# A change to a kernel

A Trainium2 kernel in Tile. Each change is traced through the code before it is run; then its result is given, and at the end why.

## The inputs

From the reference program:

~~~python
kernel_name = 'mk_gps_d1_gnn_r16_cd2c35'
~~~

The reference program's inputs, by name, type and shape:

~~~text
x: float32 [625, 1024]
src: int32 [20000]
dst: int32 [20000]
L0_gnn_W_self0: float32 [1024, 1024]
L0_gnn_W_neigh0: float32 [1024, 1024]
L0_gnn_b0: float32 [1024]
L0_gnn_W_self1: float32 [1024, 1024]
L0_gnn_W_neigh1: float32 [1024, 1024]
L0_gnn_b1: float32 [1024]
L0_mix_Wq: float32 [1024, 1024]
L0_mix_Wk: float32 [1024, 1024]
L0_mix_Wv: float32 [1024, 1024]
L0_mix_Wo: float32 [1024, 1024]
L0_mix_bo: float32 [1024]
L0_ffn_router_w: float32 [1024, 8]
L0_ffn_w1: float32 [8, 1024, 1024]
L0_ffn_w2: float32 [8, 1024, 1024]
L0_ffn_shared_gate_up: float32 [1024, 2048]
L0_ffn_shared_down: float32 [1024, 1024]
L0_ffn_shared_gate_w: float32 [1024, 1]
~~~

## The kernel

This version passes the check below. Lines that stand in the diff are not repeated here, as marked.

~~~python
from contextlib import ExitStack
import concourse.bass as bass
import concourse.tile as tile
from concourse import mybir
from concourse.bass import ds
from concourse._compat import with_exitstack
from concourse.masks import make_identity
F32 = mybir.dt.float32
F32R = mybir.dt.float32r
F16 = mybir.dt.float16
BF16 = mybir.dt.bfloat16
I32 = mybir.dt.int32
U32 = mybir.dt.uint32
AF = mybir.ActivationFunctionType
ALU = mybir.AluOpType
AX = mybir.AxisListType
N = 625
T = 125
NT = N // T
NP = N + 1
D = 1024
KT = D // 128
E = 20000
EC = E // T
GC = 32
HW = 313
NE = 8
CAP = 256
OVB = 6
ROWS = NE * CAP + OVB * 128
PARTS = ((0, 314), (314, 312))
EPS = 1e-5
MAGIC = 1.5 * 2.0 ** 23
@with_exitstack
def gps_layer(ctx: ExitStack, tc: tile.TileContext, x, src, dst,
              ws0, wn0, b0, ws1, wn1, b1, wq, wk, wv, wo, bo,
              router_w, w1, w2, sgu, sdown, sgw, out):
    nc = tc.nc
    const = ctx.enter_context(tc.tile_pool(name="const", bufs=1))
    big = ctx.enter_context(tc.tile_pool(name="big", bufs=6))
    wts = ctx.enter_context(tc.tile_pool(name="wts", bufs=3))
    tmp = ctx.enter_context(tc.tile_pool(name="tmp", bufs=3))
    small = ctx.enter_context(tc.tile_pool(name="small", bufs=4))
    psum = ctx.enter_context(tc.tile_pool(name="psum", bufs=8, space=bass.MemoryType.PSUM))
    dram = ctx.enter_context(tc.tile_pool(name="dram", bufs=1, space=bass.MemoryType.DRAM))
    def slot_t(name, dt=F32R):
        t = big.tile([128, KT, NP], dt, name=name, tag="big")
        return t
    def slot_n(name, dt=F32):
        t = big.tile([128, NT, D], dt, name=name, tag="big")
        return t
    def bank(name="ps"):
        return psum.tile([128, 512], F32, name=name, tag="ps")
    def split(srcap, hi, lo):
# ... lines 55 to 61 stand in the diff
        def add(self, ap):
            self.todo.append(ap)
# ... lines 64 to 78 stand in the diff
            lo = wts.tile([128, D], F32R, name="wlo", tag="wlo")
            split(r, hi, lo)
            b = ap.shape[2]
            return (hi.rearrange("p (a b) -> p a b", b=b), lo.rearrange("p (a b) -> p a b", b=b))
    st = Stream(3)
    def cols_ap(w, o):
# ... lines 85 to 90 stand in the diff
    def add_ts(w):
        for half in range(2):
# ... lines 93 to 100 stand in the diff
    add_ts(wn1)
    add_ts(ws1)
    for o in range(KT):
# ... lines 104 to 114 stand in the diff
                c = slice(t * T, (t + 1) * T)
                for k in range(2):
                    kt = 2 * u + k
                    f = first and kt == 0
                    s = last and kt == KT - 1
# ... lines 120 to 127 stand in the diff
                s = last and kt == KT - 1
# ... lines 129 to 134 stand in the diff
    nc.gpsimd.iota(iota, pattern=[[1, N]], base=0, channel_multiplier=0,
                   allow_small_or_imprecise_dtypes=True)
    ones = const.tile([128, 128], F32, name="ones")
    nc.vector.memset(ones, 1.0)
    eps = const.tile([128, 1], F32, name="eps")
    nc.vector.memset(eps, EPS)
    mid = const.tile([128, 1], F32, name="mid")
    nc.vector.memset(mid, -2000.0 / 4096.0)
    edges = const.tile([128, 2, EC], I32, name="edges")
    nc.sync.dma_start(edges[:T, 0, :], src.rearrange("(p c) -> p c", c=EC))
# ... lines 145 to 156 stand in the diff
            nc.vector.bn_stats(stt[:T, h, :], xt[:, h * 512:(h + 1) * 512])
        mv = small.tile([128, 2], F32, name="mv")
        nc.vector.bn_aggr(mv[:T], stt[:T])
        a = small.tile([128, 1], F32, name="lna")
        nc.vector.tensor_scalar(a[:T], mv[:T, 1:2], EPS, None, op0=ALU.add)
        y = small.tile([128, 1], F32, name="lny")
        nc.scalar.activation(y[:T], a[:T], AF.Sqrt)
        nc.vector.reciprocal(y[:T], y[:T])
        z = small.tile([128, 1], F32, name="lnz")
        nc.vector.scalar_tensor_tensor(z[:T], y[:T], y[:T, 0:1], a[:T], op0=ALU.mult, op1=ALU.mult)
        nc.vector.tensor_scalar(z[:T], z[:T], -0.5, 1.5, op0=ALU.mult, op1=ALU.add)
        nc.vector.tensor_mul(y[:T], y[:T], z[:T])
        nc.vector.tensor_scalar(yt, xt, mv[:T, 0:1], y[:T, 0:1], op0=ALU.subtract, op1=ALU.mult)
    def to_t(nat, t, hi, lo):
        for g in range(2):
            ps = bank("pst").rearrange("p (a b) -> p a b", b=128)
            for k in range(4):
                kt = 4 * g + k
                nc.tensor.transpose(ps[:, k, :T], nat[:, kt * 128:(kt + 1) * 128], ident[:T, :T])
            split(ps[:, :, :T], hi[:, 4 * g:4 * g + 4, t * T:(t + 1) * T],
                  lo[:, 4 * g:4 * g + 4, t * T:(t + 1) * T])
    def pad(*tiles):
        for t in tiles:
            nc.vector.memset(t[:, :, N:NP].bitcast(F32), 0.0)
    def recip(dsttile, a, scratch):
        nc.vector.reciprocal(dsttile, a)
        nc.vector.scalar_tensor_tensor(scratch, dsttile, -1.0, a, op0=ALU.mult, op1=ALU.mult)
        nc.vector.tensor_scalar(scratch, scratch, 2.0, None, op0=ALU.add)
        nc.vector.tensor_mul(dsttile, dsttile, scratch)
    xnh, xnl = slot_t("xnh"), slot_t("xnl")
    pad(xnh, xnl)
    for t in range(NT):
        xt = tmp.tile([128, D], F32, name="xt", tag="tmp")
        nc.sync.dma_start(xt[:T], x[t * T:(t + 1) * T, :])
        layernorm(xt[:T], xt[:T])
        to_t(xt[:T], t, xnh, xnl)
    at_ctx = ExitStack()
    atp = at_ctx.enter_context(tc.tile_pool(name="atp", bufs=1))
    ath = atp.tile([128, NT, NP], F32R, name="ath")
    atl = atp.tile([128, NT, NP], F32R, name="atl")
# ... lines 197 to 265 stand in the diff
    nc.gpsimd.memset(cbd, 0.0)
    for o in range(KT):
        ps = bank("psc")
        for t in range(NT):
            c = slice(o * 128, (o + 1) * 128)
            nc.tensor.matmul(ps[:, :128], knat[:T, t, c], vnat[:T, t, c], start=t == 0, stop=t == NT - 1)
# ... lines 272 to 296 stand in the diff
            n = min(n, N - c0)
            ps = bank("psa")
            nc.tensor.matmul(ps[:, :n], cbd[:, o, :], qt[:, o, c0:c0 + n], start=True, stop=True)
            split(ps[:, :n], aoh[:, o, c0:c0 + n], aol[:, o, c0:c0 + n])
    bsum = const.tile([128, D], F32, name="bsum", tag="shared")
    btmp = tmp.tile([128, D], F32, name="btmp", tag="tmp")
    nc.gpsimd.dma_start(bsum[:T], b1[None, :].to_broadcast([T, D]))
    nc.gpsimd.dma_start(btmp[:T], bo[None, :].to_broadcast([T, D]))
    nc.gpsimd.tensor_add(bsum[:T], bsum[:T], btmp[:T])
    accd = dram.tile([N, D], F32, name="accd")
    for half in range(2):
        hs = slice(half * 512, (half + 1) * 512)
        accs = [bank("pso") for _ in range(NT)]
        ts_half(aoh, aol, accs)
        for t in range(NT):
            xr = tmp.tile([128, 512], F32, name="xr", tag="tmp")
            nc.gpsimd.dma_start(xr[:T], x[t * T:(t + 1) * T, hs])
            nc.gpsimd.tensor_add(xr[:T], xr[:T], bsum[:T, hs])
            nc.vector.tensor_add(xr[:T], accs[t][:T, :], xr[:T])
            nc.gpsimd.dma_start(accd[t * T:(t + 1) * T, hs], xr[:T])
    xsd = dram.tile([ROWS, D], F32, name="xsd")
    ysd = dram.tile([ROWS, D], F32, name="ysd")
    zt = const.tile([128, 256], F32, name="zt")
    nc.gpsimd.memset(zt, 0.0)
    zrows = [(xsd, r) for r in range(0, ROWS, 256)] + [(ysd, r) for r in range(NE * CAP, ROWS, 256)]
    for buf, r in zrows:
        nc.gpsimd.dma_start(buf[r:r + 256, :].rearrange("(p a) (c d) -> p (a c) d", p=128, d=256),
                            zt[:, None, :].to_broadcast([128, 8, 256]))
    b0n = const.tile([KT, 128], F32, name="b0n")
    nc.gpsimd.dma_start(b0n, b0.rearrange("(k p) -> k p", p=128))
    b0t = const.tile([128, KT], F32, name="b0t")
    psb = bank("psb")
    nc.tensor.transpose(psb[:, :KT], b0n, ident[:KT, :KT])
    nc.vector.tensor_copy(b0t, psb[:, :KT])
    def neighbours(xh, xl, gh, gl):
        for half in range(2):
            hs = slice(half * 512, (half + 1) * 512)
            accs = [bank("psg") for _ in range(NT)]
            ts_half(xh, xl, accs)
            for t in range(NT):
                split(accs[t][:T, :], gh[:T, t, hs], gl[:T, t, hs])
    g0h, g0l = slot_n("g0h", F32R), slot_n("g0l", F32R)
    neighbours(xnh, xnl, g0h, g0l)
    hth, htl = slot_t("hth"), slot_t("htl")
    pad(hth, htl)
    for o in range(KT):
        accs = [bank("psh") for _ in PARTS]
        ws_tile(xnh, xnl, accs, PARTS, last=False)
        fo = slice(o * 128, (o + 1) * 128)
        for (c0, n), ps in zip(PARTS, accs):
            c = slice(c0, c0 + n)
            for s in range(NT):
                nc.tensor.matmul(ps[:, :n], g0h[:T, s, fo], ath[:T, s, c], start=False, stop=False)
                nc.tensor.matmul(ps[:, :n], g0h[:T, s, fo], atl[:T, s, c], start=False, stop=False)
                nc.tensor.matmul(ps[:, :n], g0l[:T, s, fo], ath[:T, s, c], start=False, stop=s == NT - 1)
            n = min(n, N - c0)
            c = slice(c0, c0 + n)
            hr = tmp.tile([128, 314], F32, name="hr", tag="tmp")
            nc.scalar.activation(hr[:, :n], ps[:, :n], AF.Relu, bias=b0t[:, o:o + 1])
            split(hr[:, :n], hth[:, o, c], htl[:, o, c])
    g1h, g1l = slot_n("g1h", F32R), slot_n("g1l", F32R)
    neighbours(hth, htl, g1h, g1l)
    x2 = slot_n("x2")
    for half in range(2):
        hs = slice(half * 512, (half + 1) * 512)
        accs = [bank("psx") for _ in range(NT)]
        ts_half(hth, htl, accs, last=False)
        for t in range(NT):
            c = slice(t * T, (t + 1) * T)
            ps = accs[t][:T, :]
            for s in range(NT):
                nc.tensor.matmul(ps, ath[:T, s, c], g1h[:T, s, hs], start=False, stop=False)
                nc.tensor.matmul(ps, atl[:T, s, c], g1h[:T, s, hs], start=False, stop=False)
                nc.tensor.matmul(ps, ath[:T, s, c], g1l[:T, s, hs], start=False, stop=s == NT - 1)
            nc.gpsimd.dma_start(x2[:T, t, hs], accd[c, hs])
            nc.vector.tensor_add(x2[:T, t, hs], ps, x2[:T, t, hs])
    at_ctx.close()
    xfh, xfl = slot_t("xfh"), slot_t("xfl")
    pad(xfh, xfl)
    late = ctx.enter_context(tc.tile_pool(name="late", bufs=1))
    rwf = late.tile([128, KT, 10], F32, name="rwf")
    nc.gpsimd.memset(rwf, 0.0)
    nc.gpsimd.dma_start(rwf[:, :, 0:NE], router_w.rearrange("(k p) e -> p k e", p=128))
    nc.gpsimd.dma_start(rwf[:, :, NE:NE + 1], sgw.rearrange("(k p) e -> p k e", p=128))
# ... lines 381 to 398 stand in the diff
    e256 = late.tile([128, NE], F32, name="e256")
    nc.vector.tensor_scalar(e256, it8, float(CAP), None, op0=ALU.mult)
    onesb = late.tile([128, 128], BF16, name="onesb")
    nc.vector.memset(onesb, 1.0)
    before = late.tile([128, 128], BF16, name="before")
    jp = late.tile([128, 128], F32, name="jp")
    nc.gpsimd.iota(jp, pattern=[[1, 128]], base=0, channel_multiplier=-1,
                   allow_small_or_imprecise_dtypes=True)
    nc.vector.tensor_scalar(before, jp, 0.0, None, op0=ALU.is_gt)
    def rt(name, *shape, dt=F32):
        return late.tile([128, *shape], dt, name=name)
    bc = lambda ap, n: ap[:, :, None].to_broadcast([T, NT, n])
    b8 = lambda ap: ap[:, None, :].to_broadcast([T, NT, NE])
    lg = rt("lg", NT, 10)
    nc.vector.tensor_copy(lg[:T], psr[:T])
    pm, pq, pscr = rt("pm", NT), rt("pq", NT), rt("pscr", NT)
    prob = rt("prob", NT, NE)
    nc.vector.reduce_max(pm[:T], lg[:T, :, :NE], axis=AX.X)
    nc.vector.tensor_tensor(prob[:T], lg[:T, :, :NE], bc(pm[:T], NE), op=ALU.subtract)
    nc.scalar.activation(prob[:T], prob[:T], AF.Exp)
    nc.vector.reduce_sum(pm[:T], prob[:T], axis=AX.X)
    recip(pq[:T], pm[:T], pscr[:T])
    nc.vector.tensor_tensor(prob[:T], prob[:T], bc(pq[:T], NE), op=ALU.mult)
    sg = rt("sg", NT)
    nc.scalar.activation(sg[:T], lg[:T, :, NE], AF.Sigmoid)
    top = rt("top", NT, 8)
    topi = rt("topi", NT, 8, dt=U32)
    for t in range(NT):
        nc.vector.max(top[:T, t, :], prob[:T, t, :])
        nc.vector.max_index(topi[:T, t, :], top[:T, t, :], prob[:T, t, :])
    tif = rt("tif", NT, 2)
    nc.vector.tensor_copy(tif[:T], topi[:T, :, 0:2])
    oh = [rt(f"oh{k}", NT, NE) for k in range(2)]
    for k in range(2):
        nc.vector.tensor_tensor(oh[k][:T], b8(it8[:T]), bc(tif[:T, :, k], NE), op=ALU.is_equal)
    hot = rt("hot", NT, NE, dt=BF16)
    nc.vector.tensor_add(hot[:T], oh[0][:T], oh[1][:T])
    psn = bank("psn").rearrange("p (t e) -> p t e", e=NE)
    for t in range(NT + 1):
        for s in range(min(t, NT)):
            nc.tensor.matmul(psn[:, t, :] if t == NT else psn[:T, t, :],
                             onesb[:T, :] if t == NT else onesb[:T, :T], hot[:T, s, :],
                             start=s == 0, stop=t == NT and s == NT - 1)
        if t < NT:
            nc.tensor.matmul(psn[:T, t, :], before[:T, :T], hot[:T, t, :], start=t == 0, stop=True)
    rk = rt("rk", NT + 1, NE)
    nc.vector.tensor_copy(rk[:T], psn[:T, :NT + 1, :])
    cnt = rk[:T, NT, :]
    ovn, ovt = rt("ovn", NE), rt("ovt", NE)
    nc.vector.tensor_scalar(ovn[:T], cnt, float(CAP), None, op0=ALU.is_gt)
    for m in range(1, 3):
        nc.vector.scalar_tensor_tensor(ovn[:T], cnt, float(CAP + 128 * m), ovn[:T], op0=ALU.is_gt, op1=ALU.add)
    ovb = rt("ovb", NE + 1)
    nc.vector.memset(ovb, 0.0)
    for e in range(NE):
        nc.vector.tensor_add(ovb[:T, e + 1:e + 2], ovb[:T, e:e + 1], ovn[:T, e:e + 1])
    nc.vector.tensor_scalar(ovt[:T], ovb[:T, :NE], 128.0, float(NE * CAP - CAP), op0=ALU.mult, op1=ALU.add)
    nc.vector.tensor_sub(ovt[:T], ovt[:T], e256[:T])
    sm, sl = rt("sm", NT, NE), rt("sl", NT, NE)
    nc.vector.tensor_scalar(sm[:T], rk[:T, :NT, :], float(CAP), None, op0=ALU.is_ge)
    nc.vector.tensor_tensor(sm[:T], sm[:T], b8(ovt[:T]), op=ALU.mult)
    nc.vector.tensor_add(sm[:T], sm[:T], rk[:T, :NT, :])
    nc.vector.tensor_tensor(sm[:T], sm[:T], b8(e256[:T]), op=ALU.add)
    slot = [rt(f"slot{k}", NT, dt=I32) for k in range(2)]
    slf = rt("slf", NT)
    for k in range(2):
        nc.vector.tensor_mul(sl[:T], sm[:T], oh[k][:T])
        nc.vector.reduce_sum(slf[:T], sl[:T], axis=AX.X)
        nc.vector.tensor_copy(slot[k][:T], slf[:T])
    oe, oi = rt("oe", OVB), rt("oi", OVB + 1, dt=I32)
    for j in range(OVB):
        nc.vector.tensor_scalar(ovn[:1], ovb[:1, 1:], float(j), None, op0=ALU.is_le)
        nc.vector.reduce_sum(oe[:1, j:j + 1], ovn[:1], axis=AX.X)
    nc.vector.tensor_scalar(oi[:1, :OVB], oe[:1], float(NE - 1), None, op0=ALU.min)
    nc.vector.tensor_copy(oi[:1, OVB:], ovb[:1, NE:])
    for t in range(NT):
# ... lines 475 to 518 stand in the diff
            for u in range(4):
                wh, wl = nxt()
                for b in range(blocks):
                    c = slice(b * 128, (b + 1) * 128)
                    for k in range(2):
                        kt = 2 * u + k
                        nc.tensor.matmul(accs[b], he[:, 0, kt, c], wh[:, k, :], start=kt == 0, stop=False)
                        nc.tensor.matmul(accs[b], he[:, 0, kt, c], wl[:, k, :], start=False, stop=False)
                        nc.tensor.matmul(accs[b], he[:, 1, kt, c], wh[:, k, :], start=False, stop=kt == KT - 1)
            for b in range(blocks):
# ... lines 529 to 554 stand in the diff
            nc.gpsimd.indirect_dma_start(
                out=ys[k][:T, t, :], out_offset=None, in_=ysd[:, :],
                in_offset=bass.IndirectOffsetOnAxis(ap=slot[k][:T, t:t + 1], axis=0))
    for half in range(2):
        hs = slice(half * 512, (half + 1) * 512)
        accs = [bank("psz") for _ in range(NT)]
        ts_half(sth, stl, accs)
        for t in range(NT):
            o = x2[:T, t, hs]
            for k in range(2):
                nc.vector.scalar_tensor_tensor(o, ys[k][:T, t, hs], top[:T, t, k:k + 1], o, op0=ALU.mult, op1=ALU.add)
            nc.vector.scalar_tensor_tensor(o, accs[t][:T, :], sg[:T, t:t + 1], o, op0=ALU.mult, op1=ALU.add)
            nc.sync.dma_start(out[t * T:(t + 1) * T, hs], o)
_INS = ['x', 'src', 'dst', 'L0_gnn_W_self0', 'L0_gnn_W_neigh0', 'L0_gnn_b0', 'L0_gnn_W_self1',
        'L0_gnn_W_neigh1', 'L0_gnn_b1', 'L0_mix_Wq', 'L0_mix_Wk', 'L0_mix_Wv', 'L0_mix_Wo', 'L0_mix_bo',
        'L0_ffn_router_w', 'L0_ffn_w1', 'L0_ffn_w2', 'L0_ffn_shared_gate_up', 'L0_ffn_shared_down',
        'L0_ffn_shared_gate_w']
_OUTS = [((N, D), 'float32')]
def kernel(**inputs):
    import numpy as _np
    import concourse.bacc as _bacc
    import concourse.tile as _tile
    from concourse import mybir as _mybir
    from concourse.bass_utils import run_bass_kernel_spmd as _run
    nc = _bacc.Bacc("TRN2", target_bir_lowering=False, num_devices=1)
    arrays, args = {}, []
    for name in _INS:
        a = _np.ascontiguousarray(inputs[name])
        arrays[f"in_{name}_dram"] = a
        args.append(nc.dram_tensor(f"in_{name}_dram", a.shape, _mybir.dt.from_np(a.dtype), kind="ExternalInput").ap())
    for i, (shape, dtype) in enumerate(_OUTS):
        dt = _mybir.dt.from_np(_np.dtype(dtype))
        args.append(nc.dram_tensor(f"out_{i}_dram", shape, dt, kind="ExternalOutput").ap())
    with _tile.TileContext(nc) as tc:
        gps_layer(tc, *args)
    r = _run(nc, [arrays], core_ids=[0])
    got = tuple(r.results[0][f"out_{i}_dram"] for i in range(len(_OUTS)))
    return got[0]
~~~

## The check

Each version is built for the chip and then run in the instruction-level simulator with its race detector on. The run must end, and the outputs must be finite and agree with the reference within bounds. A version can fail by a data race, a semaphore race, a deadlock, NaN or inf, wrong values, a read of memory that it has not written, or a refusal by the build. The simulator fills memory that was never written with NaN and refuses most reads of bytes that still belong to an earlier tile. Tile gives a tile its slot at its first write; tiles of one tag take their slots in the order in which the code first writes them, while other ready work may be reordered; a deadlock over slots is found when the kernel is built.

## Change 1, to the kernel above

~~~diff
--- before.py
+++ after.py
@@ -55,7 +55,8 @@
         nc.scalar.copy(hi, srcap)
         nc.vector.tensor_sub(lo, srcap, hi.bitcast(F32))
     class Stream:
-        def __init__(self, ahead):
+        def __init__(self, ahead, pool=wts, tag="wraw", pair=None):
+            self.pool, self.tag, self.pair, self.ready = pool, tag, pair, []
             self.todo, self.loaded, self.ahead, self.raw = [], 0, ahead, {}
             self.used = 0
             self.stop = None
@@ -64,19 +65,24 @@
         def load(self, upto):
             while self.loaded < min(upto, len(self.todo), self.stop or upto):
                 ap = self.todo[self.loaded]
-                r = wts.tile([128, D], F32, name="wraw", tag="wraw")
+                r = self.pool.tile([128, D], F32, name="wraw", tag=self.tag)
                 v = r.rearrange("p (a b) -> p a b", b=ap.shape[2])
                 nc.sync.dma_start(v, ap)
                 self.raw[self.loaded] = r
                 self.loaded += 1
         def next(self):
+            if self.ready:
+                return self.ready.pop(0)
             i = self.used
             self.used += 1
-            self.load(i + self.ahead)
+            self.load(max(i + self.ahead, i + 1))
             ap = self.todo[i]
             r = self.raw.pop(i)
-            hi = wts.tile([128, D], F32R, name="whi", tag="whi")
-            lo = wts.tile([128, D], F32R, name="wlo", tag="wlo")
+            if self.pair is not None:
+                hi, lo = self.pair[:, i % 2, 0, :], self.pair[:, i % 2, 1, :]
+            else:
+                hi = wts.tile([128, D], F32R, name="whi", tag="whi")
+                lo = wts.tile([128, D], F32R, name="wlo", tag="wlo")
             split(r, hi, lo)
             b = ap.shape[2]
             return (hi.rearrange("p (a b) -> p a b", b=b), lo.rearrange("p (a b) -> p a b", b=b))
@@ -85,6 +91,9 @@
         return w.rearrange("(k p) n -> p k n", p=128)[:, :, o * 128:(o + 1) * 128]
     def rows_ap(w, half, u):
         return w.rearrange("(k p) n -> p k n", p=128)[:, 2 * u:2 * u + 2, half * 512:(half + 1) * 512]
+    def pair_aps(w):
+        v = w.rearrange("(k p) n -> p k n", p=128)
+        return [v[:, 4 * g:4 * g + 4, q * 256:(q + 1) * 256] for q in range(4) for g in range(2)]
     def add_ws(w, base=0):
         for o in range(KT):
             st.add(cols_ap(w, base + o))
@@ -93,8 +102,8 @@
             for u in range(4):
                 st.add(rows_ap(w, half, u))
     add_ws(wk)
+    add_ts(wq)
     add_ts(wv)
-    add_ts(wq)
     add_ts(wo)
     add_ts(wn0)
     add_ws(ws0)
@@ -104,11 +113,12 @@
         st.add(cols_ap(sgu, o))
         st.add(cols_ap(sgu, KT + o))
     for e in range(NE):
-        add_ws(w1[e])
+        for a in pair_aps(w1[e]):
+            st.add(a)
         add_ts(w2[e])
     st.stop = len(st.todo)
     add_ts(sdown)
-    def ts_half(xh, xl, accs, first=True, last=True):
+    def ts_half(xh, xl, accs, first=True, last=True, step=None):
         for u in range(4):
             wh, wl = st.next()
             for t in range(NT):
@@ -120,8 +130,10 @@
                     nc.tensor.matmul(accs[t][:T, :], xh[:, kt, c], wh[:, k, :], start=f, stop=False)
                     nc.tensor.matmul(accs[t][:T, :], xh[:, kt, c], wl[:, k, :], start=False, stop=False)
                     nc.tensor.matmul(accs[t][:T, :], xl[:, kt, c], wh[:, k, :], start=False, stop=s)
-    def ws_tile(xh, xl, accs, parts, last=True):
-        wh, wl = st.next()
+            if step:
+                step(u)
+    def ws_tile(xh, xl, accs, parts, last=True, w=None, step=None):
+        wh, wl = w or st.next()
         for kt in range(KT):
             for (c0, n), ps in zip(parts, accs):
                 c = slice(c0, c0 + n)
@@ -129,6 +141,8 @@
                 nc.tensor.matmul(ps[:, :n], wh[:, kt, :], xh[:, kt, c], start=kt == 0, stop=False)
                 nc.tensor.matmul(ps[:, :n], wh[:, kt, :], xl[:, kt, c], start=False, stop=False)
                 nc.tensor.matmul(ps[:, :n], wl[:, kt, :], xh[:, kt, c], start=False, stop=s)
+            if step:
+                step()
     ident = const.tile([128, 128], F32, name="ident")
     make_identity(nc, ident)
     iota = const.tile([128, N], F16, name="iota")
@@ -145,12 +159,12 @@
     nc.sync.dma_start(edges[:T, 1, :], dst.rearrange("(p c) -> p c", c=EC))
     srcf = const.tile([128, EC], F32, name="srcf")
     dstf = const.tile([128, EC], F32, name="dstf")
-    dval = const.tile([128, EC], F32, name="dval")
+    sval = const.tile([128, EC], F32, name="sval")
     nc.vector.tensor_copy(srcf[:T], edges[:T, 0, :])
     nc.vector.tensor_copy(dstf[:T], edges[:T, 1, :])
-    nc.vector.tensor_scalar(dval[:T], dstf[:T], float(HW), None, op0=ALU.is_ge)
-    nc.vector.scalar_tensor_tensor(dstf[:T], dval[:T], -float(HW), dstf[:T], op0=ALU.mult, op1=ALU.add)
-    nc.vector.tensor_scalar(dval[:T], dval[:T], 4095.0, 1.0, op0=ALU.mult, op1=ALU.add)
+    nc.vector.tensor_scalar(sval[:T], srcf[:T], float(HW), None, op0=ALU.is_ge)
+    nc.vector.scalar_tensor_tensor(srcf[:T], sval[:T], -float(HW), srcf[:T], op0=ALU.mult, op1=ALU.add)
+    nc.vector.tensor_scalar(sval[:T], sval[:T], 4095.0, 1.0, op0=ALU.mult, op1=ALU.add)
     def layernorm(xt, yt):
         stt = small.tile([128, 2, 6], F32, name="bnst")
         for h in range(2):
@@ -197,69 +211,118 @@
     araw = slot_n("araw")
     NH = 10
     hotb = big.tile([128, NH, N + HW], F16, name="hotb", tag="big")
-    for g in range(EC // GC):
-        pa = [bank("pa") for _ in range(NT)]
-        for c in range(GC):
-            e = g * GC + c
-            ohs, ohd = hotb[:, e % NH, :N], hotb[:, e % NH, N:]
-            nc.vector.tensor_scalar(ohs[:T], iota[:T], srcf[:T, e:e + 1], None, op0=ALU.is_equal)
-            nc.vector.tensor_scalar(ohd[:T], iota[:T, :HW], dstf[:T, e:e + 1], dval[:T, e:e + 1],
-                                    op0=ALU.is_equal, op1=ALU.mult)
-            for s in range(NT):
-                nc.tensor.matmul(pa[s][:T, :HW], ohs[:T, s * T:(s + 1) * T], ohd[:T],
-                                 start=c == 0, stop=c == GC - 1)
-        for s in range(NT):
-            ct = tmp.tile([128, 2, HW], F32, name="ct", tag="tmp")
-            c1, c0 = ct[:T, 0, :], ct[:T, 1, :]
-            nc.scalar.activation(c1, pa[s][:T, :HW], AF.Identity, bias=mid[:T], scale=2.0 ** -12)
-            nc.gpsimd.tensor_scalar(c1, c1, MAGIC, MAGIC, op0=ALU.add, op1=ALU.subtract)
-            a0, a1 = araw[:T, s, :HW], araw[:T, s, HW:NP]
-            if g == 0:
-                nc.vector.scalar_tensor_tensor(a0, c1, -4096.0, pa[s][:T, :HW], op0=ALU.mult, op1=ALU.add)
-                nc.gpsimd.tensor_copy(a1, c1)
-            else:
-                nc.vector.scalar_tensor_tensor(c0, c1, -4096.0, pa[s][:T, :HW], op0=ALU.mult, op1=ALU.add)
-                nc.gpsimd.tensor_add(a0, a0, c0)
-                nc.gpsimd.tensor_add(a1, a1, c1)
-    dinv = tmp.tile([128, NP], F32, name="dinv", tag="tmp")
-    for c0, n in PARTS:
-        ps = bank("psd")
-        for s in range(NT):
-            nc.tensor.matmul(ps[:, :n], ones[:T, :], araw[:T, s, c0:c0 + n], start=s == 0, stop=s == NT - 1)
-        dg = tmp.tile([128, 2, 314], F32, name="dg", tag="tmp")
-        nc.vector.tensor_scalar(dg[:, 0, :n], ps[:, :n], 1.0, None, op0=ALU.max)
-        recip(dinv[:, c0:c0 + n], dg[:, 0, :n], dg[:, 1, :n])
-    for s in range(NT):
-        nc.vector.tensor_mul(araw[:T, s, :NP], araw[:T, s, :NP], dinv[:T])
-        split(araw[:T, s, :NP], ath[:T, s, :], atl[:T, s, :])
+    def count_edges():
+        for g in range(EC // GC):
+            pa = [bank("pa") for _ in range(NT)]
+            for c in range(GC):
+                e = g * GC + c
+                ohd, ohs = hotb[:, e % NH, :N], hotb[:, e % NH, N:]
+                nc.vector.tensor_scalar(ohd[:T], iota[:T], dstf[:T, e:e + 1], None, op0=ALU.is_equal)
+                nc.vector.tensor_scalar(ohs[:T], iota[:T, :HW], srcf[:T, e:e + 1], sval[:T, e:e + 1],
+                                        op0=ALU.is_equal, op1=ALU.mult)
+                for j in range(NT):
+                    nc.tensor.matmul(pa[j][:T, :HW], ohd[:T, j * T:(j + 1) * T], ohs[:T],
+                                     start=c == 0, stop=c == GC - 1)
+                if c < GC - 1:
+                    yield
+            for j in range(NT):
+                ct = tmp.tile([128, 2, HW], F32, name="ct", tag="tmp")
+                c1, c0 = ct[:T, 0, :], ct[:T, 1, :]
+                nc.scalar.activation(c1, pa[j][:T, :HW], AF.Identity, bias=mid[:T], scale=2.0 ** -12)
+                nc.gpsimd.tensor_scalar(c1, c1, MAGIC, MAGIC, op0=ALU.add, op1=ALU.subtract)
+                a0, a1 = araw[:T, j, :HW], araw[:T, j, HW:NP]
+                if g == 0:
+                    nc.vector.scalar_tensor_tensor(a0, c1, -4096.0, pa[j][:T, :HW], op0=ALU.mult, op1=ALU.add)
+                    nc.gpsimd.tensor_copy(a1, c1)
+                else:
+                    nc.vector.scalar_tensor_tensor(c0, c1, -4096.0, pa[j][:T, :HW], op0=ALU.mult, op1=ALU.add)
+                    nc.gpsimd.tensor_add(a0, a0, c0)
+                    nc.gpsimd.tensor_add(a1, a1, c1)
+            yield
+    edge_steps = count_edges()
+    todo = [0.0]
+    def edge_step():
+        todo[0] += EC / 64.0
+        while todo[0] >= 1.0:
+            todo[0] -= 1.0
+            next(edge_steps, None)
     knat = slot_n("knat")
     ksum = const.tile([128, KT], F32, name="ksum")
     krs = const.tile([128, KT], F32, name="krs")
     kscr = const.tile([128, KT], F32, name="kscr")
+    def keys_back(o, ke):
+        for t0, n in ((0, 3), (3, 2)):
+            ps = bank("pskt").rearrange("p (a b) -> p a b", b=128)
+            for t in range(n):
+                nc.tensor.transpose(ps[:T, t, :], ke[:, (t0 + t) * T:(t0 + t + 1) * T], ident)
+            nc.scalar.copy(knat[:T, t0:t0 + n, o * 128:(o + 1) * 128], ps[:T, :n, :])
+    kes = {}
+    kqb = big.tile([128, 8, 640], F32, name="kqb", tag="big")
     for o in range(KT):
         accs = [bank("psk") for _ in PARTS]
-        ws_tile(xnh, xnl, accs, PARTS)
+        ws_tile(xnh, xnl, accs, PARTS, step=edge_step)
         mx = small.tile([128, 4], F32, name="mx")
         for i, (c0, n) in enumerate(PARTS):
             nc.vector.reduce_max(mx[:, i:i + 1], accs[i][:, :min(n, N - c0)], axis=AX.X)
         nc.vector.tensor_scalar(mx[:, 2:3], mx[:, 0:1], mx[:, 1:2], -1.0, op0=ALU.max, op1=ALU.mult)
-        ke = tmp.tile([128, N], F32, name="ke", tag="tmp")
+        kes[o] = ke = kqb[:, o % 3, :N]
         for i, (c0, n) in enumerate(PARTS):
             n = min(n, N - c0)
             nc.scalar.activation(ke[:, c0:c0 + n], accs[i][:, :n], AF.Exp, bias=mx[:, 2:3],
                                  accum_out=mx[:, i:i + 1])
         nc.vector.tensor_add(ksum[:, o:o + 1], mx[:, 0:1], mx[:, 1:2])
-        for t0, n in ((0, 3), (3, 2)):
-            ps = bank("pskt").rearrange("p (a b) -> p a b", b=128)
-            for t in range(n):
-                nc.tensor.transpose(ps[:T, t, :], ke[:, (t0 + t) * T:(t0 + t + 1) * T], ident)
-            nc.vector.tensor_copy(knat[:T, t0:t0 + n, o * 128:(o + 1) * 128], ps[:T, :n, :])
+        if o:
+            keys_back(o - 1, kes[o - 1])
+    for _ in edge_steps:
+        pass
+    def adjacency():
+        for j in range(NT):
+            dg = small.tile([128, 4], F32, name="dg")
+            nc.vector.reduce_sum(dg[:T, 0:1], araw[:T, j, :N], axis=AX.X)
+            nc.vector.tensor_scalar(dg[:T, 1:2], dg[:T, 0:1], 1.0, None, op0=ALU.max)
+            recip(dg[:T, 2:3], dg[:T, 1:2], dg[:T, 3:4])
+            nc.vector.tensor_scalar(araw[:T, j, :N], araw[:T, j, :N], dg[:T, 2:3], None, op0=ALU.mult)
+            for s0, n in ((0, 3), (3, 2)):
+                ps = bank("psat").rearrange("p (a b) -> p a b", b=128)
+                for s in range(n):
+                    nc.tensor.transpose(ps[:T, s, :T], araw[:T, j, (s0 + s) * T:(s0 + s + 1) * T], ident[:T, :T])
+                c = slice(j * T, (j + 1) * T)
+                split(ps[:T, :n, :T], ath[:T, s0:s0 + n, c], atl[:T, s0:s0 + n, c])
+        for a in (ath, atl):
+            nc.vector.memset(a[:T, :, N:NP].bitcast(F32), 0.0)
+    qt = slot_t("qt", F32)
+    def queries_back(half, t, q):
+        qf = q.rearrange("p h d -> p (h d)")
+        pt = bank("psqt").rearrange("p (a b) -> p a b", b=128)
+        for k in range(4):
+            nc.tensor.transpose(pt[:, k, :T], qf[:T, k * 128:(k + 1) * 128], ident[:T, :T])
+        nc.scalar.copy(qt[:, 4 * half:4 * half + 4, t * T:(t + 1) * T], pt[:, :, :T])
+    def queries(half, accs):
+        for t in range(NT):
+            ps = accs[t][:T, :].rearrange("p (h d) -> p h d", d=64)
+            q = kqb[:, 3 + t, :512].rearrange("p (h d) -> p h d", d=64)
+            qm = small.tile([128, 3, 8], F32, name="qm")
+            nc.vector.reduce_max(qm[:T, 0, :], ps, axis=AX.X)
+            nc.vector.tensor_tensor(q[:T], ps, qm[:T, 0, :, None].to_broadcast([T, 8, 64]), op=ALU.subtract)
+            nc.scalar.activation(q[:T], q[:T], AF.Exp)
+            nc.vector.reduce_sum(qm[:T, 0, :], q[:T], axis=AX.X)
+            recip(qm[:T, 1, :], qm[:T, 0, :], qm[:T, 2, :])
+            nc.vector.tensor_tensor(q[:T], q[:T], qm[:T, 1, :, None].to_broadcast([T, 8, 64]), op=ALU.mult)
+            yield half, t, q
+    accs = [bank("psq") for _ in range(NT)]
+    ts_half(xnh, xnl, accs, step=lambda u: keys_back(KT - 1, kes[KT - 1]) if u == 0 else None)
+    back = iter(list(queries(0, accs)))
+    accs = [bank("psq") for _ in range(NT)]
+    ts_half(xnh, xnl, accs, step=lambda u: [queries_back(*a) for a in (next(back, None), next(back, None)) if a])
+    back = iter(list(queries(1, accs)))
+    adjacency()
     vnat = slot_n("vnat")
     for half in range(2):
         accs = [bank("psv") for _ in range(NT)]
-        ts_half(xnh, xnl, accs)
+        ts_half(xnh, xnl, accs, step=lambda u: [queries_back(*a) for a in (next(back, None), next(back, None)) if a])
         for t in range(NT):
-            nc.scalar.copy(vnat[:T, t, half * 512:(half + 1) * 512], accs[t][:T, :])
+            (nc.scalar.copy if t % 2 else nc.vector.tensor_copy)(
+                vnat[:T, t, half * 512:(half + 1) * 512], accs[t][:T, :])
     recip(krs, ksum, kscr)
     nc.vector.tensor_scalar(krs, krs, 0.125, None, op0=ALU.mult)
     cbd = const.tile([128, KT, 128], F32, name="cbd", tag="shared")
@@ -272,25 +335,6 @@
         for h in range(2):
             r = slice(h * 64, (h + 1) * 64)
             nc.vector.tensor_scalar(cbd[r, o, r], ps[r, r], krs[r, o:o + 1], None, op0=ALU.mult)
-    qt = slot_t("qt", F32)
-    for half in range(2):
-        accs = [bank("psq") for _ in range(NT)]
-        ts_half(xnh, xnl, accs)
-        for t in range(NT):
-            ps = accs[t][:T, :].rearrange("p (h d) -> p h d", d=64)
-            q = tmp.tile([128, 8, 64], F32, name="q", tag="tmp")
-            qm = small.tile([128, 3, 8], F32, name="qm")
-            nc.vector.reduce_max(qm[:T, 0, :], ps, axis=AX.X)
-            nc.vector.tensor_tensor(q[:T], ps, qm[:T, 0, :, None].to_broadcast([T, 8, 64]), op=ALU.subtract)
-            nc.scalar.activation(q[:T], q[:T], AF.Exp)
-            nc.vector.reduce_sum(qm[:T, 0, :], q[:T], axis=AX.X)
-            recip(qm[:T, 1, :], qm[:T, 0, :], qm[:T, 2, :])
-            nc.vector.tensor_tensor(q[:T], q[:T], qm[:T, 1, :, None].to_broadcast([T, 8, 64]), op=ALU.mult)
-            qf = q.rearrange("p h d -> p (h d)")
-            pt = bank("psqt").rearrange("p (a b) -> p a b", b=128)
-            for k in range(4):
-                nc.tensor.transpose(pt[:, k, :T], qf[:T, k * 128:(k + 1) * 128], ident[:T, :T])
-            nc.scalar.copy(qt[:, 4 * half:4 * half + 4, t * T:(t + 1) * T], pt[:, :, :T])
     aoh, aol = slot_t("aoh"), slot_t("aol")
     for o in range(KT):
         for c0, n in PARTS:
@@ -381,18 +425,37 @@
     rwh = late.tile([128, KT, 10], F32R, name="rwh")
     rwl = late.tile([128, KT, 10], F32R, name="rwl")
     split(rwf, rwh, rwl)
-    xf = []
+    xfn = slot_n("xfn")
+    sth = stl = None
     psr = bank("psr").rearrange("p (t e) -> p t e", t=NT + 3)[:, :NT, :10]
-    for t in range(NT):
-        xft = late.tile([128, D], F32, name=f"xf{t}")
-        xf.append(xft)
-        layernorm(x2[:T, t, :], xft[:T])
-        to_t(xft[:T], t, xfh, xfl)
+    def logits(t):
         c = slice(t * T, (t + 1) * T)
         for kt in range(KT):
             nc.tensor.matmul(psr[:T, t, :], xfh[:, kt, c], rwh[:, kt, :], start=kt == 0, stop=False)
             nc.tensor.matmul(psr[:T, t, :], xfh[:, kt, c], rwl[:, kt, :], start=False, stop=False)
             nc.tensor.matmul(psr[:T, t, :], xfl[:, kt, c], rwh[:, kt, :], start=False, stop=kt == KT - 1)
+    SPARTS = ((0, 3 * T - 1), (3 * T - 1, NP - 3 * T + 1))
+    def shared_mul(o, g, u):
+        for i, (c0, n) in enumerate(SPARTS):
+            n = min(n, N - c0)
+            sx = tmp.tile([128, 3 * T], F32, name="sgt", tag="tmp")
+            nc.scalar.activation(sx[:, :n], g[i][:, :n], AF.Silu)
+            nc.vector.tensor_mul(sx[:, :n], sx[:, :n], u[i][:, :n])
+            split(sx[:, :n], sth[:, o, c0:c0 + n], stl[:, o, c0:c0 + n])
+    for t in range(NT):
+        layernorm(x2[:T, t, :], xfn[:T, t, :])
+        to_t(xfn[:T, t, :], t, xfh, xfl)
+        if t == 2:
+            wg, wu = st.next(), st.next()
+            ga, up = [bank("psga")], [bank("psup")]
+            ws_tile(xfh, xfl, ga, SPARTS[:1], w=wg)
+            ws_tile(xfh, xfl, up, SPARTS[:1], w=wu)
+    ga.append(bank("psga"))
+    up.append(bank("psup"))
+    ws_tile(xfh, xfl, ga[1:], SPARTS[1:], w=wg)
+    ws_tile(xfh, xfl, up[1:], SPARTS[1:], w=wu)
+    for t in range(NT):
+        logits(t)
     it8 = late.tile([128, NE], F32, name="it8")
     nc.gpsimd.iota(it8, pattern=[[1, NE]], base=0, channel_multiplier=0,
                    allow_small_or_imprecise_dtypes=True)
@@ -475,44 +538,49 @@
         for k in range(2):
             nc.gpsimd.indirect_dma_start(
                 out=xsd[:, :], out_offset=bass.IndirectOffsetOnAxis(ap=slot[k][:T, t:t + 1], axis=0),
-                in_=xf[t][:T, :], in_offset=None)
+                in_=xfn[:T, t, :], in_offset=None)
     sth, stl = slot_t("sth"), slot_t("stl")
-    for o in range(KT):
-        ga = [bank("psga") for _ in PARTS]
-        ws_tile(xfh, xfl, ga, PARTS)
-        up = [bank("psup") for _ in PARTS]
-        ws_tile(xfh, xfl, up, PARTS)
-        for i, (c0, n) in enumerate(PARTS):
-            n = min(n, N - c0)
-            s = tmp.tile([128, 314], F32, name="sgt", tag="tmp")
-            nc.scalar.activation(s[:, :n], ga[i][:, :n], AF.Silu)
-            nc.vector.tensor_mul(s[:, :n], s[:, :n], up[i][:, :n])
-            split(s[:, :n], sth[:, o, c0:c0 + n], stl[:, o, c0:c0 + n])
-    def expert_in(row, blocks):
+    shared_mul(0, ga, up)
+    for o in range(1, KT):
+        ga = [bank("psga") for _ in SPARTS]
+        ws_tile(xfh, xfl, ga, SPARTS)
+        up = [bank("psup") for _ in SPARTS]
+        ws_tile(xfh, xfl, up, SPARTS)
+        shared_mul(o, ga, up)
+    def expert_load(row, blocks):
+        xb = late.tile([128, 2, D], F32, name="xb")
+        for b in range(blocks):
+            nc.gpsimd.dma_start(xb[:, b, :], xsd[ds(row + b * 128, 128), :])
+        return xb
+    def expert_in(xb, blocks):
         xs = big.tile([128, 2, KT, 128 * blocks], F32R, name="xs", tag="big")
         for b in range(blocks):
-            xb = tmp.tile([128, D], F32, name="xb", tag="tmp")
-            nc.gpsimd.dma_start(xb, xsd[ds(row + b * 128, 128), :])
             for g in range(2):
                 ps = bank("psxt").rearrange("p (a b) -> p a b", b=128)
                 for k in range(4):
-                    nc.tensor.transpose(ps[:, k, :], xb[:, (4 * g + k) * 128:(4 * g + k + 1) * 128], ident)
+                    nc.tensor.transpose(ps[:, k, :], xb[:, b, (4 * g + k) * 128:(4 * g + k + 1) * 128], ident)
                 split(ps, xs[:, 0, 4 * g:4 * g + 4, b * 128:(b + 1) * 128],
                       xs[:, 1, 4 * g:4 * g + 4, b * 128:(b + 1) * 128])
         return xs
-    def expert(row, blocks, xs, nxt):
+    def expert(row, blocks, xs, nxt, between=None):
         w = 128 * blocks
         he = big.tile([128, 2, KT, w], F32R, name="he", tag="big")
-        for o in range(KT):
-            ps = bank("pse")
-            wh, wl = nxt()
-            for kt in range(KT):
-                nc.tensor.matmul(ps[:, :w], wh[:, kt, :], xs[:, 0, kt, :], start=kt == 0, stop=False)
-                nc.tensor.matmul(ps[:, :w], wh[:, kt, :], xs[:, 1, kt, :], start=False, stop=False)
-                nc.tensor.matmul(ps[:, :w], wl[:, kt, :], xs[:, 0, kt, :], start=False, stop=kt == KT - 1)
-            s = tmp.tile([128, w], F32, name="set", tag="tmp")
-            nc.scalar.activation(s, ps[:, :w], AF.Silu)
-            split(s, he[:, 0, o, :], he[:, 1, o, :])
+        for q in range(KT // 2):
+            ps = [bank("pse") for _ in range(2)]
+            for g in range(2):
+                wh, wl = nxt()
+                for a in range(2):
+                    for k in range(4):
+                        kt = 4 * g + k
+                        c = slice(a * 128, (a + 1) * 128)
+                        nc.tensor.matmul(ps[a][:, :w], wh[:, k, c], xs[:, 0, kt, :], start=kt == 0, stop=False)
+                        nc.tensor.matmul(ps[a][:, :w], wh[:, k, c], xs[:, 1, kt, :], start=False, stop=False)
+                        nc.tensor.matmul(ps[a][:, :w], wl[:, k, c], xs[:, 0, kt, :], start=False, stop=kt == KT - 1)
+            s = tmp.tile([128, 2, w], F32, name="set", tag="tmp")
+            for a in range(2):
+                nc.scalar.activation(s[:, a, :], ps[a][:, :w], AF.Silu)
+            split(s, he[:, 0, 2 * q:2 * q + 2, :], he[:, 1, 2 * q:2 * q + 2, :])
+        r = between() if between else None
         for half in range(2):
             hs = slice(half * 512, (half + 1) * 512)
             accs = [bank("psy") for _ in range(blocks)]
@@ -529,26 +597,27 @@
                 y = tmp.tile([128, 512], F32, name="y", tag="tmp")
                 nc.vector.tensor_copy(y, accs[b])
                 nc.gpsimd.dma_start(ysd[ds(row + b * 128, 128), hs], y)
+        return r
+    xs = expert_in(expert_load(0, 2), 2)
     for e in range(NE):
-        xs = expert_in(e * CAP, 2)
-        expert(e * CAP, 2, xs, st.next)
+        last = e == NE - 1
+        xb = None if last else expert_load((e + 1) * CAP, 2)
+        xs = expert(e * CAP, 2, xs, st.next, None if last else lambda: expert_in(xb, 2))
     st.stop = None
+    st.load(st.used + 3)
+    st.ready = [st.next(), st.next()]
     n_over = nc.values_load(oi[0:1, OVB:OVB + 1], min_val=0, max_val=OVB)
     with tc.For_i(0, n_over, 1) as j:
         ej = nc.values_load(oi[0:1, ds(j, 1)], min_val=0, max_val=NE - 1)
         row = NE * CAP + j * 128
-        xs = expert_in(row, 1)
-        aps = []
-        for o in range(KT):
-            aps.append(w1[ds(ej, 1)].rearrange("e (k p) n -> p (e k) n", p=128)[:, :, o * 128:(o + 1) * 128])
+        ovw = big.tile([128, 2, 2, D], F32R, name="ovw", tag="big")
+        ov = Stream(1, tag="tmp", pool=tmp, pair=ovw)
+        for a in pair_aps(w1[ds(ej, 1)].rearrange("e k n -> (e k) n")):
+            ov.add(a)
         for half in range(2):
             for u in range(4):
-                aps.append(w2[ds(ej, 1)].rearrange("e (k p) n -> p (e k) n", p=128)
-                           [:, 2 * u:2 * u + 2, half * 512:(half + 1) * 512])
-        keep = (st.todo, st.loaded, st.used, st.raw)
-        st.todo, st.loaded, st.used, st.raw = aps, 0, 0, {}
-        expert(row, 1, xs, st.next)
-        st.todo, st.loaded, st.used, st.raw = keep
+                ov.add(rows_ap(w2[ds(ej, 1)].rearrange("e k n -> (e k) n"), half, u))
+        expert(row, 1, expert_in(expert_load(row, 1), 1), ov.next)
     ys = [slot_n(f"ys{k}") for k in range(2)]
     for t in range(NT):
         for k in range(2):
~~~

### Trace

1. Hunks in order.
- `Stream` gains `pool`, `tag`, `pair`, `ready`; `load(max(i+ahead, i+1))`; paired hi/lo views.
- `pair_aps`: [128,4,256] blocks; stream order becomes wk, wq, wv; w1 is fed by pairs.
- `ts_half` and `ws_tile` gain `step` and `w`.
- The 4096-packing moves from dst to src.
- `count_edges` becomes a generator; `araw` is [dst, src]; five "pa" banks stay open across yields.
- `kqb` is a new tile of tag "big"; `keys_back` is delayed; `adjacency` transposes `araw`; `qt` and the queries move before `vnat`.
- The old query block goes.
- `xfn` moves into "big"; `logits` is delayed; the first shared gate/up tile runs early in SPARTS banks.
- `xb` moves to `late`; `expert` works on bank pairs; `between` prefetches.
- The overflow loop gets its own stream on "tmp" and `ovw`; `st.ready` is filled before it.

2. Stream order. Consumption is keys (8 wk items), two query `ts_half` (wq), two value `ts_half` (wv), matching the new `add` order. With ahead 3, `max(i+3, i+1)` is unchanged. With ahead 1, item i is loaded before `raw.pop(i)`. The order agrees.

3. Edge stepping. EC = 160, GC = 32. `edge_step` runs 8 × 8 = 64 times at 2.5 steps, 160 in all. Each group yields 31 + 1 = 32 times, so five groups need 160. Trip o covers steps 20o+1 to 20o+20. Group 0 drains at step 32 (o=1), group 1 opens at step 33. The counts agree.

4. PSUM slots during the keys, 8 of tag "ps". Trip o=0: psk ×2, then pa ×5, total 7. Trip o=1: the first new psk takes the eighth slot; the second needs one from o=0, whose readers `reduce_max` and Exp are written earlier and free them. Step 33 opens new pa banks; the old ones are read by the drain at step 32, written before. `keys_back(0)` needs a pskt while 5 pa and 2 psk are held: one slot is left, and the psk banks free after Exp. The second pskt follows the `scalar.copy` of the first. No cycle arises.

5. `kqb[:, o % 3]` is written at o, read by `keys_back(o)` at the end of o+1, rewritten at o+3. `kes[7]` is column 1; the queries use columns 3 to 7. `queries(0)` writes them, and the steps of the second `ts_half` take 2, 2, 1, 0 items, all before `queries(1)` rewrites. In the value loop half 0 empties `back`, half 1 gets None. PSUM holds 5 accumulators plus psqt. Every q is read back once.

6. Slots of "big", 6, in the attention phase. First writes: xnh, xnl (2), hotb (3), kqb at the end of o=0 (4), araw at step 32 (5), knat in `keys_back(0)` (6). `qt` is first written in the second query `ts_half`; hotb's last reader is step 160, so its slot is free. `vnat` is first written after value half 0; araw is released by `adjacency()` and kqb by the `queries_back` steps, both earlier. aoh and aol: xnh, xnl, qt, knat, vnat are five; knat and vnat free after the `psc` loop. Sizes: kqb 8×640×4 = 20480 bytes equals `slot_n`, so the slot does not grow.

7. Adjacency. `araw[p, j, s]` counts edges with dst = 125j+p and src = s; column 625 is src' = 312 in the high half, always zero. The row sum over `:N` is the in-degree, as the old column sum was. The transposes give `ath[:T, s, 125j..]` = [src, dst], the layout that `g0h ... ath[:T, s, c]` expects. Column N is memset, and PARTS reads up to 626. Each entry is written.

8. PSUM slots in the router phase. At t=2 ga[0] and up[0] are written; after the loop ga[1] and up[1]. Their readers are `shared_mul(0, ga, up)`, after routing. That holds 4; psr (5, first written in `logits`), psn (6), pst transient. SPARTS is (0,374), (374,252); the first part reads columns below 375, written for t ≤ 2. `logits(t)` closes group t before `start` of t+1, which clears bits only. "whi"/"wlo" hold wg and wu, 2 of 3, until both later `ws_tile` calls. This fits.

9. "big" in the router phase: x2, xfh, xfl, xfn are 4; hth, htl, g1h, g1l were last read in the x2 loop. sth and stl make 6. xfn frees after the scatters; xfh and xfl after the shared loop. Experts: x2, sth, stl stay (3), plus xs, he, and the next xs from `between`, total 6. The old xs is already dead once the w1 stage ends. The next he waits only for earlier readers.

10. `xb`, one slot in `late`. `expert_load(e+1)` is written after `expert_in` of e has read the previous one, and is read in `between`. The lambda is called inside the same trip, so it binds the right `xb`. In `expert`, `pair_aps` item (q, g) holds k-tiles 4g..4g+3 and columns 256q; `wh[:, k, c]` gives output tile 2q+a, stored at `he[:, 0, 2q:2q+2]`. `s` is [128,2,256], 2 KiB. Correct.

11. Prefetch before the loop. `st.stop = None`; used = U. `load(U+3)` loads U, U+1, U+2 into the three "wraw" slots. `next()` for U calls `load(U+3)` again, splits U. The list `[st.next(), st.next()]` is built before assignment, so `ready` is empty during both. `next()` for U+1 loads U+3, which takes the slot of U, released by its split. Held across the loop: wraw U+2, U+3 and two whi/wlo pairs. Is any of them needed inside? The loop uses "tmp" and `ovw`, not "wts". After the loop two ready items are popped, then U+2. No cycle.

12. Overflow loop. "big": x2, sth, stl, xs, he, ovw are 6 of 6; ovw is 2×2×1024×4 = 16384 bytes. "tmp": raw, s, y are each read straight after being written, 3 slots, and 4096 bytes was already the tag's size. `ovw[:, i % 2]` is rewritten at i+2, after the matmuls of i in program order, so Tile orders the overwrite. `ds(ej, 1)` with "e k n -> (e k) n" then "(k p) n" addresses the same rows as before. ys0 and ys1 follow the loop with 5 held.

13. Operands and space. GpSimd touches only `ct` and `araw`, not PSUM. The alternating copies into `vnat` read different banks. Each `split` from PSUM has one PSUM input. `late` drops 5×4096 bytes and adds 8192. The removed blocks carry no hand-written waits. The PSUM patterns of float32r matmuls with n = 374 and 252 are even, like 314 and 312. Lines defining the rest of `expert` are printed only in part and are unchanged.

14. Weighing. No fault was followed to a failure. The riskiest points are the exact slot counts: 6 of 6 "big" slots at knat, sth/stl and in the dynamic loop, and 7 to 8 PSUM banks during the keys. The first is closed by `for _ in edge_steps: pass`, which releases hotb before `qt`; the loop is closed by `Stream(1, tag="tmp", pool=tmp, pair=ovw)`, which keeps it off the prefetched "wts" slots. The forecast is a pass, with a slot deadlock at build as the main remaining risk.

Verdict before the run: it passes the check (chance of passing: 62 in 100).

### Result

The version passed the check.

## Why change 1 passed

A near version deadlocked:

~~~text
DeadlockException: Deadlock detected!
Tile wraw_10985 (needed by I-10986, InstDMACopy from kernel.py::70) is waiting for a slot of tag 'wraw' (without tag= or offset=, a tile's tag is its name) of pool 'wts' (bufs=3); all of that tag's slots are held by wraw_10418, wraw_10424, wraw_10949.
Tile whi_10491 (needed by I-10444, BassTileLoopBlock from kernel.py::606) is waiting for a slot of tag 'whi' (without tag= or offset=, a tile's tag is its name) of pool 'wts' (bufs=3); only 2 of that tag's slots are held (by whi_10420, whi_10426), but this control-flow block can't start until as many are free as its body uses.
[cut]
~~~

From that version to this one (the hunks that bear on the fault; 3 others are left out):

~~~diff
--- before.py
+++ after.py
@@ -56,6 +56,6 @@
         nc.vector.tensor_sub(lo, srcap, hi.bitcast(F32))
     class Stream:
-        def __init__(self, ahead, pool=wts, tag="wraw"):
-            self.pool, self.tag, self.ready = pool, tag, []
+        def __init__(self, ahead, pool=wts, tag="wraw", pair=None):
+            self.pool, self.tag, self.pair, self.ready = pool, tag, pair, []
             self.todo, self.loaded, self.ahead, self.raw = [], 0, ahead, {}
             self.used = 0
@@ -79,6 +79,9 @@
             ap = self.todo[i]
             r = self.raw.pop(i)
-            hi = wts.tile([128, D], F32R, name="whi", tag="whi")
-            lo = wts.tile([128, D], F32R, name="wlo", tag="wlo")
+            if self.pair is not None:
+                hi, lo = self.pair[:, i % 2, 0, :], self.pair[:, i % 2, 1, :]
+            else:
+                hi = wts.tile([128, D], F32R, name="whi", tag="whi")
+                lo = wts.tile([128, D], F32R, name="wlo", tag="wlo")
             split(r, hi, lo)
             b = ap.shape[2]
@@ -607,5 +611,6 @@
         ej = nc.values_load(oi[0:1, ds(j, 1)], min_val=0, max_val=NE - 1)
         row = NE * CAP + j * 128
-        ov = Stream(1, tag="tmp", pool=tmp)
+        ovw = big.tile([128, 2, 2, D], F32R, name="ovw", tag="big")
+        ov = Stream(1, tag="tmp", pool=tmp, pair=ovw)
         for a in pair_aps(w1[ds(ej, 1)].rearrange("e k n -> (e k) n")):
             ov.add(a)
~~~

The weakest place is the entry to `tc.For_i(0, n_over, 1)`. The change prefetches just before it: `st.ready = [st.next(), st.next()]` holds 2 of the 3 "whi" and 2 of the 3 "wlo" slots, and two loaded "wraw" tiles stay unsplit. All are last read after the loop.

The deciding rule comes from the message, which states it for this control-flow block and the tag "whi": the block can't start until as many slots of that tag are free as its body uses. In the near version `Stream(1, tag="tmp", pool=tmp)` moved only the raw tiles, and `next()` still took `wts.tile(... tag="whi")` inside the body. The block I-10444 waited for whi_10491. whi_10420 and whi_10426, likely the two `ready` items, could be released only by matmuls after the block. The wait of wraw_10985 is likely a consequence: a load after the loop, behind splits that cannot run. Tile found the cycle while building, so no program existed.

The passing version gives the stream `pair=ovw`, so hi and lo are views `self.pair[:, i % 2, 0, :]` and `self.pair[:, i % 2, 1, :]`, and the body takes nothing from "wts". In "big", x2, sth and stl hold 3 of 6 slots, and the body needs 3: `xs`, `he`, `ovw`. A run on the chip: not run.

The trace in hindsight. The forecast was right. Steps 11 and 12 decided it: two whi/wlo pairs held, none needed inside, "big" 6 of 6.

Step 14 is false in "`for _ in edge_steps: pass`, which releases hotb": 64 calls × 2.5 = 160 steps already emit everything, so that loop adds no instruction; hotb's last read is step 160, in trip o=7, as step 6 says.

Step 13 is false in "GpSimd touches only `ct` and `araw`": it also issues the load into `xb` and the scatter from `xfn`; neither is PSUM. Step 13 is also false in saying that the rest of `expert` is "printed only in part": the diff and the kernel listing together print all of it.

The entry rule for a loop block was never stated; the count met it. The build settles the slot doubts of step 14.

To carry over. When tiles are prefetched before a dynamic loop and consumed after it, list every tag the loop body allocates, including those inside helpers, and check that the slots held across the loop plus those the body uses fit in `bufs`.
